# A change to a kernel

A Trainium2 kernel in raw Bass. Each change is traced through the code before it is run; then its result is given, and at the end why.

## The inputs

From the reference program:

~~~python
kernel_name = 'mk_audio_tower_d2_tok_audfeat1024_r4_02861c'
~~~

The reference program's inputs, by name, type and shape:

~~~text
x: float32 [4, 128, 750]
L0_tok_W: float32 [256, 128]
L0_tok_b: float32 [256]
L0_attn_Wq: float32 [256, 256]
L0_attn_bq: float32 [256]
L0_attn_Wk: float32 [256, 256]
L0_attn_bk: float32 [256]
L0_attn_Wv: float32 [256, 256]
L0_attn_bv: float32 [256]
L0_attn_Wo: float32 [256, 256]
L0_attn_bo: float32 [256]
L0_ffn_w_router: float32 [256, 8]
L0_ffn_fc1_w: float32 [8, 256, 512]
L0_ffn_fc2_w: float32 [8, 256, 256]
L0_ffn_gate_w: float32 [256, 512]
L0_ffn_up_w: float32 [256, 512]
L0_ffn_down_w: float32 [512, 256]
L1_attn_Wq: float32 [512, 256]
L1_attn_Wkv_down: float32 [64, 256]
L1_attn_Wk_up: float32 [512, 64]
L1_attn_Wv_up: float32 [512, 64]
L1_attn_Wo: float32 [256, 512]
L1_ffn_W_fc: float32 [1024, 256]
L1_ffn_ln_w: float32 [1024]
L1_ffn_ln_b: float32 [1024]
L1_ffn_W_proj: float32 [256, 1024]
~~~

## The kernel

This version passes the check below. Parts that the changes do not touch are left out, as marked.

~~~python
from contextlib import ExitStack
import numpy as np
import concourse.bass as bass
from concourse import mybir
F32 = mybir.dt.float32
F32R = mybir.dt.float32r
I32 = mybir.dt.int32
U32 = mybir.dt.uint32
ALU = mybir.AluOpType
ACT = mybir.ActivationFunctionType
AX = mybir.AxisListType
B, C, T, D = 4, 128, 750, 256
TT = 125
NT = T // TT
NG = B * NT
KD = D // 128
E, I, ISH = 8, 256, 512
# ... lines 18 to 24 left out
HALF = T // 2
# ... lines 26 to 36 left out
def build(nc, a, out, stop="F"):
    with ExitStack() as ctx:
# ... lines 39 to 56 left out
        xT = sb("xT", [128, KD, T])
# ... lines 58 to 71 left out
        fc1, fc2, gate, up, down, end = lay(
            late_at, ("fc1", [E, KD, 2 * I], F32), ("fc2", [E, KD, D], F32), ("gate", [KD, ISH], F32),
            ("up", [KD, ISH], F32), ("down", [ISH // 128, D], F32))
        assert end <= late_at + KB
        act_s, x_all, after_rows = lay(early_at, ("act_s", [ISH // 128, 2 * HALF], F32), ("x_all", [NG, D], F32))
        xT_late, end = lay(after_rows, ("xT_late", [KD, B * HALF], F32))
# ... lines 78 to 82 left out
        wq1, wk_up, wv_up, wo1, end = lay(
            early_at + 4 * 2 * HALF * ISH // 128, ("wq1", [LH, D], F32), ("wk_up", [LH, LAT], F32),
# ... lines 85 to 115 left out
        silu_s = sb("silu_s", [128, 2, HALF])
# ... lines 117 to 128 left out
        before = sb("before", [128, TT])
# ... lines 130 to 158 left out
        def bank(i, lo=0, hi=BANK, p0=0, p1=128):
            return PS[p0:p1, i * BANK + lo:i * BANK + hi]
# ... lines 161 to 178 left out
        gu_mm, silu_s_ready, act_s_ready, down_mm, h_shared = (sem("gu_mm"), sem("silu_s_ready"), sem("act_s_ready"),
                                                               sem("down_mm"), sem("h_shared"))
# ... lines 181 to 208 left out
        CUTS = ((0, HALF), (HALF, T))
# ... lines 210 to 216 left out
        def rsqrt(dve, var, y, e, t, seq, at, steps=None):
            for k in range(LN_CHAIN) if steps is None else steps:
                if k and steps is None:
                    dve.wait_ge(seq, at + k)
                if k == 0:
                    op = dve.tensor_scalar(e, var, LN_EPS, None, ALU.add)
                elif k == 1:
                    op = dve.tensor_scalar(y.bitcast(I32), e.bitcast(I32), 1, None, ALU.logical_shift_right)
                elif k == 2:
                    op = dve.tensor_scalar(y.bitcast(I32), y.bitcast(I32), -1.0, float(RSQRT_SEED), ALU.mult, ALU.add)
                elif k % 3 == 0:
                    op = dve.scalar_tensor_tensor(t, y, 0.5, y, ALU.mult, ALU.mult)
                elif k % 3 == 1:
                    op = dve.tensor_tensor(t, t, e, ALU.mult)
                else:
                    op = dve.scalar_tensor_tensor(y, t, 1.5, y, ALU.subtract, ALU.mult, reverse0=True)
                op.then_inc(seq, 1)
        LN_CALL = 2 * NT + LN_CHAIN
        R_CALL = 2 * NT + 3
        LNX_CALL = 6 + LN_CHAIN
        LNF_CALL = 9 + LN_CHAIN + 1
        def layernorm(dve, g0, at, times, n=NT, seq=ln_seq, ready=xn_ready):
            for t in range(n):
                dve.bn_stats(bn6[0:TT, t, :], h[0:TT, g0 + t, :]).then_inc(seq, 1)
            wait_apart(dve, "dve", seq, at + n, times)
            for t in range(n):
                dve.bn_aggr(mv[0:TT, t, :], bn6[0:TT, t, :]).then_inc(seq, 1)
            dve.wait_ge(seq, at + 2 * n)
            rsqrt(dve, mv[0:TT, 0:n, 1], yr[0:TT, 0:n], ve[0:TT, 0:n], yt[0:TT, 0:n], seq, at + 2 * n)
            dve.wait_ge(seq, at + 2 * n + LN_CHAIN)
            for t in range(n):
                dve.tensor_scalar(xn[0:TT, t, :], h[0:TT, g0 + t, :], mv[0:TT, t, 0:1], yr[0:TT, t:t + 1],
                                  ALU.subtract, ALU.mult).then_inc(ready, 1)
        block = ctx.enter_context(nc.Block())
        @block.sync
        def _(sp):
# ... lines 253 to 262 left out
            for w, n in ((gate, "gate"), (up, "up"), (down, "down")):
# ... lines 264 to 273 left out
            def load(j, p):
                sp.dma_start(xg[:, p, :], xs_dram[bass.ds(j * SLOT, SLOT), :]).then_inc(xg_loaded[p], 16)
            if stop != "A":
                sp.wait_ge(scattered, 16 * 2 * NG)
                sp.wait_ge(down_mm, NG)
# ... lines 279 to 285 left out
                with sp.Fori(1, NSLOT // 2) as i:
# ... lines 287 to 293 left out
            if stop == "F":
                with sp.Fori(0, NGR) as g:
                    sp.wait_ge(h_out, 3 * g + 3)
                    sp.dma_start(out.rearrange("b (t p) d -> p (b t) d", p=TT)[:, bass.ds(3 * g, 3), :],
                                 h[0:TT, bass.ds(3 * g, 3), :]).then_inc(stored, 16)
# ... lines 299 to 309 left out
        def _(pool):
# ... lines 311 to 331 left out
            with pool.Fori(0, B) as b:
                for t in range(NT):
                    pool.wait_ge(xn_ready, NT * b + t + 1)
                    pool.tensor_tensor(h[0:TT, b * NT + t, :], h[0:TT, b * NT + t, :], bo0[0:TT, :], ALU.add)\
# ... lines 336 to 338 left out
            with pool.Fori(0, B) as b:
# ... lines 340 to 345 left out
            for t in range(NG):
                for c in range(2):
                    pool.indirect_dma_start(
                        out=xs_dram[:, :], out_offset=bass.IndirectOffsetOnAxis(ap=row[0:TT, c, t:t + 1], axis=0),
# ... lines 350 to 352 left out
            def gather(b):
                for i in range(NT):
# ... lines 355 to 357 left out
                    for c in range(2):
                        pool.indirect_dma_start(
                            out=ring[0:TT, i, c, :], out_offset=None, in_=ys_dram[:, :],
                            in_offset=bass.IndirectOffsetOnAxis(ap=row[0:TT, c, t:t + 1], axis=0))\
# ... lines 362 to 373 left out
            def combine(b, i):
                t = b * NT + i
                pool.wait_ge(gathered[i], 32 * (b + 1))
                pool.tensor_tensor(ring[0:TT, i, :, :], ring[0:TT, i, :, :],
                                   share[0:TT, :, t:t + 1].to_broadcast([TT, 2, D]), ALU.mult).then_inc(rows_scaled, 1)
                pool.wait_ge(rows_scaled, t - NT + 1)
                for c in range(2):
                    if c:
                        pool.wait_ge(h_moe, 2 * t + 1)
                    pool.tensor_tensor(h[0:TT, t, :], ring[0:TT, i, c, :], h[0:TT, t, :], ALU.add).then_inc(h_moe, 1)
# ... lines 384 to 396 left out
            with pool.Fori(0, NG) as t:
                pool.wait_ge(fx_ready, t + 1)
                pool.tensor_tensor(h[0:TT, t, :], h[0:TT, t, :], b_out[0:TT, :], ALU.add).then_inc(h_biased2, 1)
            pool.wait_ge(passed["pool"], passes["pool"])
        @block.vector
        def _(dve):
            dve.memset(decay[:, :], 1.0 - ALPHA).then_inc(const_made, 1)
            dve.wait_ge(wA_loaded, WA)
            dve.tensor_scalar(bq0s[:, :], bq0[:, :], 1.0 / 16, None, ALU.mult).then_inc(const_made, 1)
# ... lines 406 to 408 left out
            def averages(b):
                ew, at = 6 * b, b % B
                dve.tensor_scalar(x_scaled[:, :], x_in[:, at, :], ALPHA / 2, None, ALU.mult).then_inc(ew_step, 1)
                dve.tensor_scalar(fwd[:, 0:1], x_in[:, at, 0:1], 0.5, None, ALU.mult).then_inc(ew_step, 1)
                dve.tensor_scalar(bwd[:, T - 1:T], x_in[:, at, T - 1:T], 0.5, None, ALU.mult).then_inc(ew_step, 1)
                dve.wait_ge(ew_step, ew + 3)
                dve.tensor_tensor_scan(fwd[:, 1:T], decay[:, 0:1].to_broadcast([128, T - 1]), x_scaled[:, 1:T],
                                       fwd[:, 0:1], ALU.mult, ALU.add).then_inc(ew_step, 1)
                dve.tensor_tensor_scan(bwd[:, T - 2::-1], decay[:, 0:1].to_broadcast([128, T - 1]),
                                       x_scaled[:, T - 2::-1], bwd[:, T - 1:T], ALU.mult, ALU.add).then_inc(ew_step, 1)
                dve.wait_ge(ew_step, ew + 5)
                dve.tensor_tensor(ewma[:, :], fwd[:, :], bwd[:, :], ALU.add).then_inc(ew_step, 1)
            def dve_tok(b, t, at):
                dve.wait_ge(tok_mm, NT * b + t + 1)
                dve.tensor_tensor(h[0:TT, b * NT + t, :], bank(at, 0, D, 0, TT), b_tok[0:TT, :], ALU.add)\
# ... lines 424 to 429 left out
            with dve.Fori(0, B) as b:
                averages(b + 1)
                for t in range(NT):
                    dve.wait_ge(v_mm, NT * b + t + 1)
                    dve.tensor_tensor(v0[0:TT, t, :], bank(t, 0, D, 0, TT), bv0[0:TT, :], ALU.add).then_inc(v_ready, 1)
                def dve_scores(i):
# ... lines 436 to 438 left out
                    dve.tensor_tensor(diag, diag, mask[0:TT, :], ALU.add).then_inc(s_masked, 1)
# ... lines 440 to 447 left out
                def dve_h(i):
                    dve.wait_ge(wo_mm, NT * b + i + 1)
                    dve.wait_ge(h_biased, NT * b + i + 1)
                    dve.tensor_tensor(h[0:TT, b * NT + i, :], bank(7, D, 2 * D, 0, TT), h[0:TT, b * NT + i, :],
                                      ALU.add).then_inc(h_attn, 1)
                dve_scores(0)
                dve_scores(1)
                for i in range(NT + 2):
# ... lines 456 to 472 left out
                    if i == 5:
# ... lines 474 to 477 left out
                        for t in range(NT):
                            dve.tensor_scalar(xn[0:TT, t, :], h[0:TT, (b + 1) * NT + t, :], mv[0:TT, t, 0:1],
                                              yr[0:TT, t:t + 1], ALU.subtract, ALU.mult).then_inc(xn_ready, 1)
            if stop == "A":
                return
            MB = ISH // 128
            def dve_act_s(c, half, m):
                dve.wait_ge(silu_s_ready, MB * c + m + 1)
                dve.tensor_tensor(act_s[:, m, half * HALF:(half + 1) * HALF], silu_s[:, m % 2, :],
                                  bank(2 * (m % 3) + 1, 0, HALF), ALU.mult).then_inc(act_s_ready, 1)
            def dve_h_shared(c, b, half):
                for t in range(3):
                    dve.wait_ge(down_mm, 3 * c + t + 1)
                    hh = h[0:TT, b * NT + half * 3 + t, :]
                    dve.tensor_tensor(hh, bank(6 + t % 2, 0, D, 0, TT), hh, ALU.add).then_inc(h_shared, 1)
# ... lines 493 to 495 left out
            with dve.Fori(0, B) as b:
# ... lines 497 to 504 left out
                for t in range(NT):
                    dve.max_index(top_i[0:TT, t, :], top[0:TT, t, :], logits[0:TT, t, :]).then_inc(routed, 1)
                dve.tensor_tensor(gap[0:TT, 0, bass.ds(b * NT, NT)], top[0:TT, :, 1], top[0:TT, :, 0], ALU.subtract)\
                    .then_inc(gap_ready, 1)
                dve.wait_ge(routed, r + 2 * NT)
                dve.tensor_copy(top_f[0:TT, :, :], top_i[0:TT, :, 0:2]).then_inc(routed, 1)
                dve.wait_ge(routed, r + 2 * NT + 1)
                for c in range(2):
                    dve.tensor_tensor(hot[0:TT, c, bass.ds(b * NT, NT), :],
                                      top_f[0:TT, :, c:c + 1].to_broadcast([TT, NT, E]),
                                      iota_e[0:TT, :].unsqueeze(1).to_broadcast([TT, NT, E]), ALU.is_equal)\
                        .then_inc(routed, 1)
                dve.wait_ge(routed, r + R_CALL)
                dve_act_s(b, 0, 0)
                at, nxt = LN_CALL * (B + 2 + b), (b + 1) % B * NT
                for t in range(NT):
                    dve.bn_stats(bn6[0:TT, t, :], h[0:TT, nxt + t, :]).then_inc(ln_seq, 1)
                dve_act_s(b, 0, 1)
                wait_apart(dve, "dve", ln_seq, at + NT, B)
                for t in range(NT):
                    dve.bn_aggr(mv[0:TT, t, :], bn6[0:TT, t, :]).then_inc(ln_seq, 1)
                dve.wait_ge(ln_seq, at + 2 * NT)
                rsqrt(dve, mv[0:TT, 0:NT, 1], yr[0:TT, 0:NT], ve[0:TT, 0:NT], yt[0:TT, 0:NT], ln_seq, at + 2 * NT)
                dve_act_s(b, 0, 2)
                dve.wait_ge(ln_seq, at + LN_CALL)
                dve.wait_ge(x_kept, NT * b + NT)
                for t in range(NT):
                    dve.tensor_scalar(xn[0:TT, t, :], h[0:TT, nxt + t, :], mv[0:TT, t, 0:1], yr[0:TT, t:t + 1],
                                      ALU.subtract, ALU.mult).then_inc(xn_ready, 1)
                    if t == 1:
                        dve_act_s(b, 0, 3)
                dve_h_shared(b, b, 0)
            steps = [0]
            def step(ins):
                steps[0] += 1
                ins.then_inc(rows_step, 1)
                dve.wait_ge(rows_step, steps[0])
            dve.tensor_tensor(hots[0:TT, :, :], hot[0:TT, 0, :, :], hot[0:TT, 1, :, :], ALU.add)\
                .then_inc(hots_ready, 1)
            dve.wait_ge(share_exp, 1)
            step(dve.tensor_scalar(gap[0:TT, 0, :], gap[0:TT, 1, :], 1.0, None, ALU.add))
            step(dve.reciprocal(share[0:TT, 0, 0:NG], gap[0:TT, 0, :]))
            step(dve.tensor_tensor(share[0:TT, 1, 0:NG], share[0:TT, 0, 0:NG], gap[0:TT, 1, :], ALU.mult))
            dve.wait_ge(rank_mm, 1)
            step(dve.tensor_copy(tot[0:TT, :, :], bank(7, 0, NG * E, 0, TT).rearrange("p (t e) -> p e t", e=E)))
            flat = lambda v: v[0:TT, :, :].rearrange("p e t -> p (e t)")
            step(dve.tensor_tensor_scan(flat(incl), flat(restart), flat(tot), 0.0, ALU.mult, ALU.add))
            step(dve.tensor_tensor(over[0:TT, :, :], incl[0:TT, :, NG - 1:NG].to_broadcast([TT, E, NG]),
                                   iota_c[0:TT, :].unsqueeze(1).to_broadcast([TT, E, NG]), ALU.is_gt))
            step(dve.tensor_reduce(n_slots[0:TT, :], over[0:TT, :, :], AX.X, ALU.add))
            step(dve.tensor_tensor_scan(slot_end[0:TT, :], ones[0:TT, 0:E], n_slots[0:TT, :], 0.0, ALU.mult, ALU.add))
            step(dve.tensor_tensor(slot_beg[0:TT, :], slot_end[0:TT, :], n_slots[0:TT, :], ALU.subtract))
            step(dve.tensor_tensor(incl[0:TT, :, :], incl[0:TT, :, :], tot[0:TT, :, :], ALU.subtract))
            step(dve.scalar_tensor_tensor(base[0:TT, :, :], slot_beg[0:TT, :].unsqueeze(2).to_broadcast([TT, E, NG]),
                                          float(SLOT), incl[0:TT, :, :], ALU.mult, ALU.add))
            step(dve.tensor_tensor(place[0:TT, :, :], bank(6, 0, NG * E, 0, TT).rearrange("p (t e) -> p t e", e=E),
                                   base[0:TT, :, :].rearrange("p e t -> p t e"), ALU.add))
            for c in range(2):
                step(dve.tensor_tensor(picked[0:TT, c, :, :], hot[0:TT, c, :, :], place[0:TT, :, :], ALU.mult))
                step(dve.tensor_reduce(row_f[0:TT, c, :], picked[0:TT, c, :, :], AX.X, ALU.add))
            dve.tensor_copy(row[0:TT, :, :], row_f[0:TT, :, :]).then_inc(rows_ready, 1)
            step(dve.tensor_tensor(ended[:, :, :], slot_end[0:1, :].unsqueeze(1).to_broadcast([1, NSLOT, E]),
# ... lines 567 to 576 stand in the diff
            def dve_uT(j, p):
                dve.wait_ge(u_turned, j + 1)
                dve.tensor_copy(uT[:, p, :, :], bank(4 + p, 0, KD * SLOT).rearrange("p (k q) -> p k q", k=KD))\
                    .then_inc(uT_ready, 1)
            dve_expert(0, 0)
            dve_uT(0, 0)
            dve_expert(1, 1)
            with dve.Fori(1, NSLOT // 2) as i:
                for p in range(2):
                    dve_uT(2 * i + p - 1, 1 - p)
                    dve_expert(2 * i + p, p)
            dve_uT(NSLOT - 1, 1)
            dve.wait_ge(wF_loaded, 4 * 16)
            for c, w in enumerate((wf_raw, wp_raw)):
                dve.tensor_reduce(absum[:, c:c + 1], w[:, :], AX.X, ALU.add, apply_absolute_value=True)\
                    .then_inc(absum_ready, 1)
            dve.wait_ge(gamma_mm, 1)
            half = 0.5 / (FH * D)
            dve.tensor_scalar(above[:, :], bank(7, 0, 2), half, GAMMA_EPS / 2, ALU.mult, ALU.add).then_inc(tern_step, 1)
            dve.wait_ge(tern_step, 1)
            dve.tensor_scalar(below[:, :], above[:, :], -1.0, None, ALU.mult).then_inc(tern_step, 1)
            negs = probs[:, :, :].rearrange("p a t -> p (a t)")[:, 0:FH]
            flat_f = w_f[:, :, :].rearrange("p k n -> p (k n)")
            flat_p = w_p[:, :, :].rearrange("p k n -> p (k n)")
            for n in range(4):
                c, lo = n // 2, n % 2 * FH
                w, q = (wf_raw, flat_f) if c == 0 else (wp_raw, flat_p)
                dve.wait_ge(tern_step, 2 + 2 * n)
                dve.tensor_scalar(negs, w[:, lo:lo + FH], below[:, c:c + 1], -1.0, ALU.is_lt, ALU.mult)\
                    .then_inc(tern_step, 1)
                dve.wait_ge(tern_step, 3 + 2 * n)
                dve.scalar_tensor_tensor(q[:, lo:lo + FH], w[:, lo:lo + FH], above[:, c:c + 1], negs,
                                         ALU.is_gt, ALU.add).then_inc(tern_step, 1)
            for t in range(NT):
                dve.wait_ge(gathered[t], 32)
                for c in range(2):
                    if c:
                        dve.wait_ge(h_moe, 2 * t + 1)
                    dve.scalar_tensor_tensor(h[0:TT, t, :], ring[0:TT, t, c, :], share[0:TT, c, t:t + 1],
                                             h[0:TT, t, :], ALU.mult, ALU.add).then_inc(h_moe, 1)
            dve.wait_ge(h_moe, 2 * NT)
            if stop == "M":
                return
            dve.sem_inc(o_ready, 1)
            dve.memset(o_T[:, :, :], 0.0).then_inc(o_zeroed, 1)
            def dve_k(b, c):
                lo, hi = CUTS[c]
                dve.wait_ge(kv_hi, 3 * b + c + 1)
                dve.tensor_tensor(k_lo[:, b % 2, lo:hi], bank(7, 0, hi - lo), k_hi[:, b % 2, lo:hi].bitcast(F32),
                                  ALU.subtract).then_inc(kv_ready, 1)
            def dve_v(b):
                dve.wait_ge(kv_hi, 3 * b + 3)
                dve.tensor_tensor(v_st[0:TT, :, LAT:2 * LAT],
                                  bank(7, 0, NT * LAT, 0, TT).rearrange("p (t l) -> p t l", l=LAT),
                                  v_st[0:TT, :, 0:LAT].bitcast(F32), ALU.subtract).then_inc(kv_ready, 1)
            def dve_q(b, p, c):
                lo, hi = CUTS[c]
                dve.wait_ge(q_hi, 4 * (PAIRS * b + p) + 2 * c + 2)
                for n in range(2):
                    own, other = ((0, 64), (64, 128))[::1 - 2 * n]
                    q = q_st[:, 2 * (p % 2) + n, lo:hi]
                    dve.tensor_tensor(q[other[0]:other[1], :], bank(7, 0, hi - lo, own[0], own[1]),
# ... lines 639 to 653 left out
            def dve_o(g):
                t, n = g % NT, g // NT % 2
                dve.wait_ge(pv1_mm, first + g + 1)
                dve.tensor_reduce(o_T[:, n, t * TT:(t + 1) * TT],
                                  bank(6, 0, 2 * TT).rearrange("p (a q) -> p q a", a=2), AX.X, ALU.add)\
                    .then_inc(o_ready, 1)
            def dve_out(slot, b, i, at=7):
                dve.wait_ge(out1_mm, NT * slot + i + 1)
                hh = h[0:TT, b * NT + i, :]
                dve.tensor_tensor(hh, bank(at, 0, D, 0, TT), hh, ALU.add).then_inc(h_lat, 1)
            def dve_ln(b, s):
                at = LN_CALL * (2 * B + 3 + b)
# ... lines 666 to 672 left out
                if s == STATS_AT[-1] + 1:
                    wait_apart(dve, "dve", ln_seq, at + NT, B)
                    for t in range(NT):
                        dve.bn_aggr(mv[0:TT, t, :], bn6[0:TT, t, :]).then_inc(ln_seq, 1)
                if s in CHAIN_AT:
                    for k in (2 * CHAIN_AT.index(s), 2 * CHAIN_AT.index(s) + 1):
                        dve.wait_ge(ln_seq, at + 2 * NT + k)
                        rsqrt(dve, mv[0:TT, 0:NT, 1], yr[0:TT, 0:NT], ve[0:TT, 0:NT], yt[0:TT, 0:NT], ln_seq,
                              at + 2 * NT, [k])
                if s in NORM_AT:
                    if s == NORM_AT[0]:
                        dve.wait_ge(ln_seq, at + LN_CALL)
                    t = 2 * NORM_AT.index(s)
                    for t in (t, t + 1):
                        dve.tensor_scalar(xn[0:TT, t, :], h[0:TT, nxt + t, :], mv[0:TT, t, 0:1], yr[0:TT, t:t + 1],
                                          ALU.subtract, ALU.mult).then_inc(xn_ready, 1)
# ... lines 689 to 703 left out
            with dve.Fori(0, B) as b:
# ... lines 705 to 734 left out
            def dve_x_part(g, f):
                at = LNX_CALL * g
# ... lines 737 to 739 left out
                elif f == 1:
                    wait_apart(dve, "dve", lnx_seq, at + 3, rounds(g))
                    for t in range(3):
                        dve.bn_aggr(mv[0:TT, t, :], bn6[0:TT, t, :]).then_inc(lnx_seq, 1)
                else:
                    for k in (2 * f - 4, 2 * f - 3):
                        dve.wait_ge(lnx_seq, at + 6 + k)
                        rsqrt(dve, mv[0:TT, 0:3, 1], yr[0:TT, 0:3], ve[0:TT, 0:3], yt[0:TT, 0:3], lnx_seq, at + 6, [k])
            def dve_x_norm(g):
                dve.wait_ge(lnx_seq, LNX_CALL * (g + 1))
                for t in range(3):
                    dve.tensor_scalar(xn[0:TT, t, :], h[0:TT, 3 * g + t, :], mv[0:TT, t, 0:1], yr[0:TT, t:t + 1],
                                      ALU.subtract, ALU.mult).then_inc(fx_ready, 1)
# ... lines 753 to 761 left out
            def dve_norm(g):
                at = LNF_CALL * g
                wait_apart(dve, "dve", lnf_seq, at + 6, rounds(g))
                for t in range(3):
                    dve.bn_aggr(mv_f[0:TT, t, :], bn_f[0:TT, t, :, :].rearrange("p c s -> p (c s)")).then_inc(lnf_seq, 1)
                dve.wait_ge(lnf_seq, at + 9)
                rsqrt(dve, mv_f[0:TT, :, 1], yr_f[0:TT, :], ve_f[0:TT, :], yt_f[0:TT, :], lnf_seq, at + 9)
                dve.wait_ge(lnf_seq, at + 9 + LN_CHAIN)
                dve.scalar_tensor_tensor(nm_f[0:TT, :], mv_f[0:TT, :, 0], -1.0, yr_f[0:TT, :], ALU.mult, ALU.mult)\
                    .then_inc(lnf_seq, 1)
            def dve_n_lo(g, f):
                dve.wait_ge(n_hi_ready, FB * g + f + 1)
                dve.scalar_tensor_tensor(n_lo[:, f, :], bank(f % 2, 0, GT), ln_w[:, f:f + 1],
                                         n_hi[:, f, :].bitcast(F32), ALU.mult, ALU.subtract).then_inc(n_split, 1)
            def dve_out(g, t):
                dve.wait_ge(proj_mm, 3 * g + t + 1)
                dve.wait_ge(h_biased2, 3 * g + t + 1)
                hh = h[0:TT, 3 * g + t, :]
                dve.tensor_tensor(hh, bank(6 + t % 2, 0, D, 0, TT), hh, ALU.add).then_inc(h_out, 1)
# ... lines 781 to 803 left out
            with dve.Fori(0, NGR // 2 - 1) as i:
# ... lines 805 to 807 left out
            dve_step(NGR - 1, 1, False, False)
            dve.wait_ge(passed["dve"], passes["dve"])
        @block.scalar
        def _(act):
            act.wait_ge(const_made, 2)
            act.wait_ge(wA_loaded, WA)
            def act_xT0(b):
                for t in range(NT):
                    act.wait_ge(xn_turned, NT * b + t + 1)
                    act.copy(xT[:, :, t * TT:(t + 1) * TT],
                             bank(t, 0, KD * TT).rearrange("p (k q) -> p k q", k=KD)).then_inc(xT_ready, 1)
            act_xT0(0)
            with act.Fori(0, B) as b:
                for j in range(8):
                    m, half, isk = j // 2 % 2, j % 2, j // 4
                    dst = (kT if isk else qT)[:, m, half * 375:(half + 1) * 375]
                    act.wait_ge(qk_mm, 8 * b + j + 1)
                    act.activation(dst, bank(j, 0, 375), ACT.Identity,
                                   bias=(bk0 if isk else bq0s)[:, m:m + 1], scale=1.0 if isk else 1.0 / 16)\
                        .then_inc(qk_ready, 1)
                def act_exp(i):
                    n, s = (i + 1) * TT, i % 2
                    act.wait_ge(max_ready, NT * b + i + 1)
                    act.activation(probs[0:TT, s, 0:n], bank(2 * s, 0, n, 0, TT), ACT.Exp,
                                   bias=negmax[0:TT, s:s + 1], scale=1.0, accum_out=rowsum[0:TT, s:s + 1])\
                        .then_inc(probs_ready, 1)
                def act_ctx(i):
                    act.wait_ge(pv_mm, NT * b + i + 1)
                    act.wait_ge(rinv_ready, NT * b + i + 1)
                    act.mul(ctxt[0:TT, :], bank(6, 0, D, 0, TT), rinv[0:TT, i % 4:i % 4 + 1]).then_inc(ctx_ready, 1)
                def act_ctxT(i):
                    act.wait_ge(ctx_turned, NT * b + i + 1)
                    act.copy(ctxT[:, :, :], bank(7, 0, KD * TT).rearrange("p (k q) -> p k q", k=KD))\
                        .then_inc(ctxT_ready, 1)
                act_exp(0)
                for i in range(NT + 2):
                    if i + 1 < NT:
                        act_exp(i + 1)
                    if i >= 2:
                        act_ctxT(i - 2)
                    if 1 <= i <= NT:
                        act_ctx(i - 1)
                    if i == NT:
                        act_xT0(b + 1)
            if stop == "A":
                return
            MB = ISH // 128
            def act_silu_s(c, m):
                act.wait_ge(gu_mm, MB * c + m + 1)
                if m >= 2:
                    act.wait_ge(act_s_ready, MB * c + m - 1)
                act.activation(silu_s[:, m % 2, :], bank(2 * (m % 3), 0, HALF), ACT.Silu).then_inc(silu_s_ready, 1)
            with act.Fori(0, B) as b:
                for t in range(NT):
                    act.wait_ge(xn_turned, NT * (b + 1) + NG + t + 1)
                    act.copy(xT[:, :, t * TT:(t + 1) * TT],
                             bank(t, 0, KD * TT).rearrange("p (k q) -> p k q", k=KD)).then_inc(xT_ready, 1)
                act_silu_s(b, 0)
                act.wait_ge(xT_ready, NT * (b + 1) + NG + NT)
                act.copy(xT_late[:, :, bass.ds(b * HALF, HALF)], xT[:, :, HALF:T]).then_inc(x_late, 1)
                for m in range(1, MB):
                    act_silu_s(b, m)
# ... lines 870 to 878 stand in the diff
                    .then_inc(xgT_ready, 1)
            def act_silu(j, p):
                act.wait_ge(fc1_mm, j + 1)
                act.activation(silu[:, p, :], bank(2 + p, 0, I), ACT.Silu).then_inc(silu_ready, 1)
            def act_y(j, p, wait):
                act.wait_ge(fc2_mm, j + 1)
                if wait:
                    act.wait_ge(y_stored[p], 8 * (j - p))
                act.copy(y_out[:, p, :], bank(6 + p, 0, D)).then_inc(y_ready, 1)
            def store_y(j, p):
                act.wait_ge(y_ready, j + 1)
                act.dma_start(ys_dram[bass.ds(j * SLOT, SLOT), :], y_out[:, p, :]).then_inc(y_stored[p], 16)
            act_xgT(0, 0)
            act_silu(0, 0)
            act_xgT(1, 1)
            act_silu(1, 1)
            act_xgT(2, 0)
            act_y(0, 0, False)
            act_silu(2, 0)
            store_y(0, 0)
            act_xgT(3, 1)
            act_y(1, 1, False)
            act_silu(3, 1)
            store_y(1, 1)
            with act.Fori(2, NSLOT // 2) as i:
                for p in range(2):
                    act_xgT(2 * i + p, p)
                    act_y(2 * i + p - 2, p, True)
                    act_silu(2 * i + p, p)
                    store_y(2 * i + p - 2, p)
            for p in range(2):
                act_y(NSLOT - 2 + p, p, True)
                store_y(NSLOT - 2 + p, p)
            if stop == "M":
                return
            act.wait_ge(w_mm, 1)
            for c in range(2):
                act.mul(w_qk[:, 2 * c:2 * c + 2, :, :],
                        bank(c).rearrange("p (n k m) -> p n k m", n=2, k=KD), HD ** -0.5).then_inc(w_folded, 1)
            for c in range(4):
                act.copy(w_vo[:, 2 * c:2 * c + 2, :], bank(2 + c).rearrange("p (n m) -> p n m", n=2))\
                    .then_inc(w_folded, 1)
            def act_xT1(b, t):
                act.wait_ge(xn_turned, NT * b + C_TURNED + t + 2)
                act.copy(xT[:, :, t * TT:(t + 2) * TT],
                         bank(7, 0, KD * 2 * TT).rearrange("p (k q) -> p k q", k=KD)).then_inc(xT_ready, 2)
            def act_k(b, c):
                lo, hi = CUTS[c]
                act.wait_ge(kv_mm, 3 * b + c + 1)
                act.copy(k_hi[:, b % 2, lo:hi], bank(7, 0, hi - lo)).then_inc(kv_hi, 1)
            def act_v(b):
                act.wait_ge(kv_mm, 3 * b + 3)
                act.copy(v_st[0:TT, :, 0:LAT], bank(7, 0, NT * LAT, 0, TT).rearrange("p (t l) -> p t l", l=LAT))\
                    .then_inc(kv_hi, 1)
            def act_q(b, p, c):
                lo, hi = CUTS[c]
                act.wait_ge(q_mm, 2 * (PAIRS * b + p) + c + 1)
                for n, (p0, p1) in enumerate(((0, 64), (64, 128))):
                    act.copy(q_st[p0:p1, 2 * (p % 2) + n, lo:hi], bank(7, 0, hi - lo, p0, p1)).then_inc(q_hi, 1)
            def act_exp1(g):
                act.wait_ge(max1_ready, first + g + 1)
# ... lines 940 to 965 left out
            with act.Fori(0, B) as b:
# ... lines 967 to 1015 left out
            with act.Fori(0, NGR // 2 - 1) as i:
# ... lines 1017 to 1021 left out
        def _(pe):
            pe.wait_ge(wA_loaded, WA)
            pe.wait_ge(ident_made, 4)
            def embed(t, at):
                pe.matmul(bank(at, 0, D, 0, TT), ewma[:, t * TT:(t + 1) * TT], w_tok[:, :],
# ... lines 1027 to 1038 left out
            with pe.Fori(0, B) as b:
                pe.wait_ge(xT_ready, NT * b + NT)
                for j in range(8):
                    m, half, w = j // 2 % 2, j % 2, (wk0 if j // 4 else wq0)
                    for k in range(KD):
                        mm = pe.matmul(bank(j, 0, 375), w[:, k, m * 128:(m + 1) * 128],
                                       xT[:, k, half * 375:(half + 1) * 375], start=k == 0, stop=k == KD - 1)
                    mm.then_inc(qk_mm, 1)
                for t in range(NT):
                    pe.wait_ge(qk_ready, 8 * b + t + 1)
                    for k in range(KD):
                        mm = pe.matmul(bank(t, 0, D, 0, TT), xT[:, k, t * TT:(t + 1) * TT], wv0[:, k, :],
                                       start=k == 0, stop=k == KD - 1)
                    mm.then_inc(v_mm, 1)
                pe.wait_ge(qk_ready, 8 * b + 8)
                pe.wait_ge(v_ready, NT * b + NT)
                def scores(i):
                    n, s = (i + 1) * TT, 2 * (i % 2)
                    if i >= 2:
                        pe.wait_ge(probs_ready, NT * b + i - 1)
                    for lo in range(0, n, BANK):
                        hi = min(n, lo + BANK)
                        for k in range(KD):
                            mm = pe.matmul(bank(s, lo, hi, 0, TT), qT[:, k, i * TT:(i + 1) * TT], kT[:, k, lo:hi],
                                           start=k == 0, stop=k == KD - 1)
                    mm.then_inc(s_mm, 1)
                def turn_probs(i):
                    pe.wait_ge(probs_ready, NT * b + i + 1)
                    if i >= 1:
                        pe.wait_ge(pT_ready, NT * b + i)
                    for k in range(i + 1):
                        mm = pe.transpose(bank(4, k * 128, k * 128 + TT, 0, TT),
                                          probs[0:TT, i % 2, k * TT:(k + 1) * TT], ident[0:TT, 0:TT])
                    mm.then_inc(p_turned, 1)
                def weigh_values(i):
                    pe.wait_ge(pT_ready, NT * b + i + 1)
                    for k in range(i + 1):
                        mm = pe.matmul(bank(6, 0, D, 0, TT), pT[0:TT, i % 2, k, :], v0[0:TT, k, :],
                                       start=k == 0, stop=k == i)
                    mm.then_inc(pv_mm, 1)
                def turn_ctx(i):
                    pe.wait_ge(ctx_ready, NT * b + i + 1)
                    if i >= 1:
                        pe.wait_ge(h_attn, NT * b + i)
                    for k in range(KD):
                        mm = pe.transpose(bank(7, k * TT, (k + 1) * TT), ctxt[0:TT, k * 128:(k + 1) * 128],
                                          ident[0:TT, 0:TT])
                    mm.then_inc(ctx_turned, 1)
                def project(i):
                    pe.wait_ge(ctxT_ready, NT * b + i + 1)
                    for k in range(KD):
                        mm = pe.matmul(bank(7, D, 2 * D, 0, TT), ctxT[:, k, :], wo0[:, k, :],
                                       start=k == 0, stop=k == KD - 1)
                    mm.then_inc(wo_mm, 1)
                scores(0)
                scores(1)
                for i in range(NT + 2):
                    if i < NT:
                        turn_probs(i)
                    if i + 2 < NT:
                        scores(i + 2)
                    if i >= 2:
                        turn_ctx(i - 2)
                    if 1 <= i <= NT:
                        weigh_values(i - 1)
                    if i < 3:
                        pe.wait_ge(ew_step, 6 * (b + 2))
                        for t in (2 * i, 2 * i + 1):
                            if t:
                                pe.wait_ge(h_tok, NT * (b + 1) + t)
                            embed(t, 5)
                    if i >= 2:
                        project(i - 2)
                    if i == NT:
                        turn_x0(b + 1)
                pe.wait_ge(h_attn, NT * b + NT)
# ... lines 1115 to 1128 stand in the diff
                for t in range(3):
                    if t == 2:
                        pe.wait_ge(h_shared, 3 * c + 1)
                    for m in range(MB):
                        mm = pe.matmul(bank(6 + t % 2, 0, D, 0, TT),
                                       act_s[:, m, half * HALF + t * TT:half * HALF + (t + 1) * TT], down[:, m, :],
                                       start=m == 0, stop=m == MB - 1)
                    mm.then_inc(down_mm, 1)
                pe.wait_ge(h_shared, 3 * c + 3)
            pe.wait_ge(wM_loaded, 6 * 16)
            pe.wait_ge(h_attn, NG)
            with pe.Fori(0, B) as b:
                for t in range(NT):
                    pe.wait_ge(xn_ready, NT * (b + 1) + NG + t + 1)
                    for k in range(KD):
                        mm = pe.transpose(bank(t, k * TT, (k + 1) * TT), xn[0:TT, t, k * 128:(k + 1) * 128],
                                          ident[0:TT, 0:TT])
                    mm.then_inc(xn_turned, 1)
                pe.wait_ge(xT_ready, NT * (b + 1) + NG + NT)
                for t in range(NT):
                    for k in range(KD):
# ... lines 1150 to 1156 stand in the diff
            pe.wait_ge(consts_m, 8)
# ... lines 1158 to 1168 stand in the diff
                    mm = pe.transpose(bank(p, k * SLOT, (k + 1) * SLOT), xg[:, p, k * 128:(k + 1) * 128], ident[:, :])
                mm.then_inc(xg_turned, 1)
            def turn_u(j, p):
                pe.wait_ge(u_ready, j + 1)
                for k in range(KD):
                    mm = pe.transpose(bank(4 + p, k * SLOT, (k + 1) * SLOT), u[:, p, k * 128:(k + 1) * 128], ident[:, :])
                mm.then_inc(u_turned, 1)
            def first(j, p, e):
                pe.wait_ge(xgT_ready, j + 1)
                for k in range(KD):
                    mm = pe.matmul(bank(2 + p, 0, 2 * I), xgT[:, p, k, :], fc1[:, e, k, :],
                                   start=k == 0, stop=k == KD - 1)
                mm.then_inc(fc1_mm, 1)
            def second(j, p, e, wait=True):
                pe.wait_ge(uT_ready, j + 1)
                if wait:
                    pe.wait_ge(y_ready, j - 1)
                for k in range(KD):
                    mm = pe.matmul(bank(6 + p, 0, D), uT[:, p, k, :], fc2[:, e, k, :],
                                   start=k == 0, stop=k == KD - 1)
                mm.then_inc(fc2_mm, 1)
            def expert_of(j):
                return pe.value_load(slot_e[0:1, bass.ds(j, 1)], min_val=0, max_val=E - 1)
            pe.wait_ge(rows_ready, 2)
            turn_x(0, 0)
            first(0, 0, expert_of(0))
            turn_x(1, 1)
            turn_u(0, 0)
            first(1, 1, expert_of(1))
            turn_x(2, 0)
            second(0, 0, expert_of(0), False)
            turn_u(1, 1)
            first(2, 0, expert_of(2))
            turn_x(3, 1)
            second(1, 1, expert_of(1), False)
            turn_u(2, 0)
            first(3, 1, expert_of(3))
            with pe.Fori(2, NSLOT // 2) as i:
                for p in range(2):
                    j = 2 * i + p
                    e_second, e_first = expert_of(j - 2), expert_of(j)
                    turn_x(j, p)
                    second(j - 2, p, e_second)
                    turn_u(j - 1, 1 - p)
                    first(j, p, e_first)
            second(NSLOT - 2, 0, expert_of(NSLOT - 2))
            turn_u(NSLOT - 1, 1)
            second(NSLOT - 1, 1, expert_of(NSLOT - 1))
            pe.wait_ge(absum_ready, 2)
            pe.wait_ge(y_ready, NSLOT)
            pe.matmul(bank(7, 0, 2), ones[:, :], absum[:, :], start=True, stop=True).then_inc(gamma_mm, 1)
            pe.wait_ge(tern_step, 1)
            if stop == "M":
                return
            pe.wait_ge(wC_loaded, 7 * 16)
            pe.wait_ge(y_ready, NSLOT)
            for n in range(LH):
                for k in range(KD):
                    col = (n // 2 * KD + k) * 128 + n % 2 * LAT
                    pe.matmul(bank(0, col, col + LAT), wq1[0:HD, n, k * 128:(k + 1) * 128], wk_up[0:HD, n, :],
                              start=True, stop=True)
                mm = pe.matmul(bank(2 + n // 2, n % 2 * D, (n % 2 + 1) * D), wv_up[0:HD, n, :], wo1[0:HD, n, :],
# ... lines 1231 to 1240 left out
            def keys(b, c):
                lo, hi = CUTS[c]
                for k in range(KD):
                    mm = pe.matmul(bank(7, 0, hi - lo), w_kv[:, k, :], xT[:, k, lo:hi], start=k == 0, stop=k == KD - 1)
                mm.then_inc(kv_mm, 1)
            def values():
                for t in range(NT):
                    for k in range(KD):
                        mm = pe.matmul(bank(7, t * LAT, (t + 1) * LAT, 0, TT), xT[:, k, t * TT:(t + 1) * TT],
                                       w_kv[:, k, 0:LAT], start=k == 0, stop=k == KD - 1)
                mm.then_inc(kv_mm, 1)
            def queries(b, p, c):
# ... lines 1253 to 1255 left out
                for k in range(KD):
                    mm = pe.matmul(bank(7, 0, hi - lo), w_qp[:, k, :], xT[:, k, lo:hi], start=k == 0, stop=k == KD - 1)
# ... lines 1258 to 1286 left out
            def project1(p, i, at=7):
                for n in range(2):
                    mm = pe.matmul(bank(at, 0, D, 0, TT), o_T[:, n, i * TT:(i + 1) * TT],
# ... lines 1290 to 1327 left out
            with pe.Fori(0, B) as b:
# ... lines 1329 to 1414 left out
            def step3(g, p, more=True, more2=True, first=False):
                if more:
                    pe.wait_ge(x_split, KD * g + 2 * KD)
                for f in range(FB):
                    turn_n(g, p, f)
                    if more and f < 6:
                        fc(g + 1, 1 - p, *divmod(f, 2))
# ... lines 1422 to 1434 left out
            with pe.Fori(1, NGR // 2 - 1) as i:
# ... lines 1436 to 1439 left out
def layout(x, L0_tok_W, L0_tok_b, L0_attn_Wq, L0_attn_bq, L0_attn_Wk, L0_attn_bk, L0_attn_Wv, L0_attn_bv, L0_attn_Wo,
# ... lines 1441 to 1446 left out
    arrays = dict(
        x=x, tok_wT=np.asarray(L0_tok_W).T, tok_b=L0_tok_b, wq0=kp(L0_attn_Wq), wk0=kp(L0_attn_Wk), wv0=kp(L0_attn_Wv),
        wo0=kp(L0_attn_Wo), bq0=cols(L0_attn_bq), bk0=cols(L0_attn_bk), bv0=L0_attn_bv, bo0=L0_attn_bo,
        router=kp(L0_ffn_w_router), fc1=kp(L0_ffn_fc1_w), fc2=kp(L0_ffn_fc2_w), gate=kp(L0_ffn_gate_w), up=kp(L0_ffn_up_w),
        down=kp(L0_ffn_down_w), wq1=heads(L1_attn_Wq), wkvdT=kp(np.asarray(L1_attn_Wkv_down).T), wk_up=heads(L1_attn_Wk_up),
# ... lines 1452 to 1465 left out
~~~

## The check

Each version is built for the chip and then run in the instruction-level simulator with its race detector on. The run must end, and the outputs must be finite and agree with the reference within bounds. A version can fail by a data race, a semaphore race, a deadlock, NaN or inf, wrong values, a read of memory that it has not written, or a refusal by the build. The simulator fills memory that was never written with NaN and refuses most reads of bytes that still belong to an earlier tile. The race detector takes semaphore waits and drains, with what follows from them, as order. Queue order serves between TensorE's matmuls and transposes, except in the row-tile case below; on another engine it does not order a compute instruction's write after an earlier compute instruction's read, whatever the distance. It also counts as data races, when nothing orders them, two engines on one PSUM bank and 32-partition quadrant, reads included; two matmuls from different row tiles of one tiling mode into one bank and quadrant; and two Pool instructions in which different Q7 cores both read or both write the same 16 partitions, the cores being counted from each operand's start partition. A wait on an engine's compute instruction covers its earlier compute instructions. Most reads of SBUF or PSUM bytes last written under another tensor's name are refused, padding included.

## Change 1, to the kernel above

~~~diff
--- before.py
+++ after.py
@@ -567,10 +567,20 @@
                                    iota_j[0:1, :].unsqueeze(2).to_broadcast([1, NSLOT, E]), ALU.is_le))
             step(dve.tensor_reduce(slot_e_f[:, :], ended[:, :, :], AX.X, ALU.add))
             dve.tensor_scalar(slot_e[:, :], slot_e_f[:, :], float(E - 1), None, ALU.min).then_inc(rows_ready, 1)
-            with dve.Fori(0, B) as b:
-                for m in range(MB):
-                    dve_act_s(b + B, 1, m)
-                dve_h_shared(b + B, b, 1)
+            def dve_h_late(b):
+                for t in range(3):
+                    n = 3 * b + t
+                    dve.wait_ge(down_mm, 3 * B + n + 1)
+                    hh = h[0:TT, b * NT + 3 + t, :]
+                    dve.tensor_tensor(hh, bank(6 + n % 2, 0, D, 0, TT), hh, ALU.add).then_inc(h_shared, 1)
+            for n in range(MB * B):
+                b, m = divmod(n, MB)
+                dve.wait_ge(silu_s_ready, MB * B + n + 1)
+                dve.tensor_tensor(act_s[:, m, b % 2 * HALF:(b % 2 + 1) * HALF], silu_s[:, n % 2, :],
+                                  bank(2 * (n % 3) + 1, 0, HALF), ALU.mult).then_inc(act_s_ready, 1)
+                if b and m == 0:
+                    dve_h_late(b - 1)
+            dve_h_late(B - 1)
             def dve_expert(j, p):
                 dve.wait_ge(silu_ready, j + 1)
                 dve.tensor_tensor(u[:, p, :], silu[:, p, :], bank(2 + p, I, 2 * I), ALU.mult).then_inc(u_ready, 1)
@@ -870,9 +880,11 @@
                 act.wait_ge(x_late, b + 1)
             act.wait_ge(gap_ready, B)
             act.activation(gap[0:TT, 1, :], gap[0:TT, 0, :], ACT.Exp).then_inc(share_exp, 1)
-            with act.Fori(B, 2 * B) as c:
-                for m in range(MB):
-                    act_silu_s(c, m)
+            for n in range(MB * B):
+                act.wait_ge(gu_mm, MB * B + n + 1)
+                if n >= 2:
+                    act.wait_ge(act_s_ready, MB * B + n - 1)
+                act.activation(silu_s[:, n % 2, :], bank(2 * (n % 3), 0, HALF), ACT.Silu).then_inc(silu_s_ready, 1)
             def act_xgT(j, p):
                 act.wait_ge(xg_turned, j + 1)
                 act.copy(xgT[:, p, :, :], bank(p, 0, KD * SLOT).rearrange("p (k q) -> p k q", k=KD))\
@@ -1115,14 +1127,14 @@
             if stop == "A":
                 return
             MB = ISH // 128
-            def gate_up(c, rows):
+            def gate_up(c):
                 for m in range(MB):
                     if m >= 3:
                         pe.wait_ge(act_s_ready, MB * c + m - 2)
                     for w, o in ((gate, 0), (up, 1)):
                         for k in range(KD):
                             mm = pe.matmul(bank(2 * (m % 3) + o, 0, HALF), w[:, k, m * 128:(m + 1) * 128],
-                                           rows(k), start=k == 0, stop=k == KD - 1)
+                                           xT[:, k, 0:HALF], start=k == 0, stop=k == KD - 1)
                     mm.then_inc(gu_mm, 1)
             def down_s(c, half):
                 pe.wait_ge(act_s_ready, MB * c + MB)
@@ -1150,7 +1162,7 @@
                         mm = pe.matmul(bank(6, t * E, (t + 1) * E, 0, TT), xT[:, k, t * TT:(t + 1) * TT],
                                        router[:, k, :], start=k == 0, stop=k == KD - 1)
                 mm.then_inc(router_mm, 1)
-                gate_up(b, lambda k: xT[:, k, 0:HALF])
+                gate_up(b)
                 pe.wait_ge(logits_ready, b + 1)
                 down_s(b, 0)
             pe.wait_ge(hots_ready, 1)
@@ -1158,11 +1170,32 @@
             flat = hots[0:TT, :, :].rearrange("p t e -> p (t e)")
             pe.matmul(bank(6, 0, NG * E, 0, TT), before[0:TT, :], flat, start=True, stop=True)
             pe.matmul(bank(7, 0, NG * E, 0, TT), ones[0:TT, 0:TT], flat, start=True, stop=True).then_inc(rank_mm, 1)
+            def down_late(b):
+                pe.wait_ge(act_s_ready, MB * (B + b + 1))
+                for t in range(3):
+                    n = 3 * b + t
+                    if n >= 2:
+                        pe.wait_ge(h_shared, 3 * B + n - 1)
+                    at = b % 2 * HALF + t * TT
+                    for m in range(MB):
+                        mm = pe.matmul(bank(6 + n % 2, 0, D, 0, TT), act_s[:, m, at:at + TT], down[:, m, :],
+                                       start=m == 0, stop=m == MB - 1)
+                    mm.then_inc(down_mm, 1)
             pe.wait_ge(rows_ready, 1)
             pe.wait_ge(x_late, B)
-            with pe.Fori(0, B) as b:
-                gate_up(b + B, lambda k: xT_late[:, k, bass.ds(b * HALF, HALF)])
-                down_s(b + B, 1)
+            for n in range(MB * B):
+                b, m = divmod(n, MB)
+                if n >= 3:
+                    pe.wait_ge(act_s_ready, MB * B + n - 2)
+                for w, o in ((gate, 0), (up, 1)):
+                    for k in range(KD):
+                        mm = pe.matmul(bank(2 * (n % 3) + o, 0, HALF), w[:, k, m * 128:(m + 1) * 128],
+                                       xT_late[:, k, b * HALF:(b + 1) * HALF], start=k == 0, stop=k == KD - 1)
+                mm.then_inc(gu_mm, 1)
+                if b and m == 0:
+                    down_late(b - 1)
+            down_late(B - 1)
+            pe.wait_ge(h_shared, 6 * B)
             def turn_x(j, p):
                 pe.wait_ge(xg_loaded[p], 8 * (j - p) + 16)
                 for k in range(KD):
~~~

### Trace

1. Hunks in order.
- DVE late phase: the `Fori` over `dve_act_s(b + B, 1, m)` becomes a static run n = 0..15. It touches `act_s` half `b % 2`, `silu_s[:, n % 2, :]`, up banks `2 * (n % 3) + 1`, `silu_s_ready` and `act_s_ready`. `dve_h_late` touches banks 6 and 7, `h`, `down_mm` and `h_shared`.
- ACT late phase: static n = 0..15 with gate banks `2 * (n % 3)`, `silu_s`, `gu_mm` and `act_s_ready`.
- PE `gate_up`: the `rows` argument is replaced by `xT[:, k, 0:HALF]`.
- PE call site: `gate_up(b)`.
- PE late phase: `down_late` plus a static loop over `xT_late`, banks 0 to 7, `gu_mm`, `down_mm`, and a final wait on `h_shared`.

2. Constants: MB = 512/128 = 4, B = 4, NT = 6, NG = 24, HALF = 375, TT = 125. After the first phase, which runs c = 0..3, the counts are gu_mm 16, silu_s_ready 16, act_s_ready 16, down_mm 12 and h_shared 12. Late item n raises the first three to 17+n, and late down tile n raises the last two to 13+n.

3. `gate_up(b)` in the first phase: the old lambda gave exactly `xT[:, k, 0:HALF]`. The waits and banks stay as they were; of the two printed callers this one is updated, and the late phase's is replaced by the static loop. Nothing changes there.

4. PE gate/up writes. Do they overwrite a bank still being read? n = 0, 1, 2 write banks 0-1, 2-3 and 4-5 with no new wait. The previous readers are first-phase products and silus. `down_s(3, 0)` had waited `act_s_ready` for MB*3+MB = 16, and each product waits `silu_s_ready`, so both readers are done. n = 3 reuses banks 0-1 and waits for 16+1 = 17, which is product 0. n = 8 reuses banks 4-5 (8 % 3 = 2) and waits for 22, which is product 5, their previous user. n = 15 uses banks 0-1 and waits for 29, product 12. Product k follows silu k, so the gate bank is released too.

5. ACT `silu_s`. n = 0 and 1 have no slot wait. Slots 0 and 1 were last read by first-phase products 14 and 15. ACT waits `gu_mm` for 17 and 18, increments PE issues only after its `act_s_ready` wait for 16, so order follows. n = 2 waits for 16+1 = 17, product 0, on slot 0. n = 9 waits for 24, product 7, on slot 1. n = 15 waits for 30, product 13, slot 1. Parity and count agree.

6. DVE products. Product n waits `silu_s_ready` for 17+n. Does that also cover the up bank? Silu n waits `gu_mm` for 17+n, and that increment sits on the last up matmul, after all gate matmuls. The bank is complete. The operands are one PSUM tensor and one SBUF tensor with an SBUF result, so the two-PSUM-inputs warning in the Trainium skill's PSUM page is not met.

7. `act_s` halves. The old late phase used only half 1; b = 0 and 2 now write half 0. At n = 0 the last reader of half 0 is `down_s(3, 0)`. `dve_h_shared(3, 3, 0)` ends with a `down_mm` wait for 12, which covers all its matmuls. At n = 4 half 1 is written for the first time. `wq1` begins at `early_at + 4 * 2 * HALF * ISH // 128`, 12000 bytes in, just past the four 750-element float rows, and `x_all` also follows `act_s`, so the printed layout puts neither on half 1 or half 0. Any further overlay lies in left-out lines.

8. Reuse inside the late phase: n = 8 (b = 2, half 0) overwrites what `down_late(0)` reads. At n = 4 DVE ran `dve_h_late(0)`, whose last wait is down_mm 12+2+1 = 15, the final tile of `down_late(0)`. So n = 8 is ordered. n = 12 (half 1) follows `dve_h_late(1)`, issued after product 8, with down_mm 18. Products 5 to 7 and 9 to 11 write the half not being read or are ahead of any reader of it.

9. Does `down_late` read complete products? `down_late(0)` waits `act_s_ready` for 20, products 0 to 3. `down_late(2)` waits for 28, products 8 to 11, half 0. `down_late(3)` waits for 32, half 1. Both sides use offset `b % 2 * HALF`, and the tiles cover 0 to 375.

10. Banks 6 and 7. Late tiles 0 and 1 have no `h_shared` wait. The earlier DVE readers are `tot` (bank 7) and `place` (bank 6), each in a `step` before `rows_ready` 1, which PE waits for. Tile 2 (bank 6) waits for 12+1 = 13, tile 0 added. Tile 3 (b = 1, t = 0, bank 7) waits for 14, tile 1 added. Tile 11 (bank 7) waits for 22, tile 9. DVE uses the same `3 * b + t` parity. While DVE adds from one bank PE writes the other, so no bank is shared.

11. Can the engines block one another? PE order: gate/up 0 to 4, down 0, gate/up 5 to 8, down 1, and so on. DVE order: products 0 to 4, adds 0, products 5 to 8, adds 1. `down_late(0)` needs products 0 to 3, whose inputs were issued before it. Product 4 needs gu_mm 21, issued before `down_late(0)`. Adds 0 need down_mm 13 to 15; tile 2 needs only the first add. PE's n = 5 wait is 19, already due. ACT needs only gate/up matmuls and products two back. The last round, b = 3, has products 12 to 15 after their gate/up work, then `down_late(3)` and `dve_h_late(3)`. No cycle appears.

12. `h` values: `h[0:TT, b * NT + 3 + t, :]` is the old `half * 3 + t` with half 1. Each tile is added once. Earlier DVE reads of `h`, including the wrapped `bn_stats` at b = 3, precede many `step` waits on later DVE instructions, which order them. The columns `b * HALF:(b + 1) * HALF` of `xT_late` match what ACT copied, and `x_late` is waited for up to B.

13. Exit. The removed `down_s` waits ended at h_shared 3*7+3 = 24; the new one waits for 6*B = 24. Then `turn_x(0, 0)` writes bank 0, last used by late n = 15; act_s_ready 32 was waited for in `down_late(3)`. Banks 2 to 5 are free by the same wait, and 6 and 7 by h_shared 24. SP's `down_mm` wait for NG = 24 is still reached, only by the last late tile.

14. Names: new loops bind plain integers, `b`, `m` and `n` on DVE and PE and `n` on ACT. Closures over the attention loop's `b` have already been called, and later loops rebind `b`. Each semaphore that the new loops increment keeps a single incrementing engine. The matmuls are 375 and 256 columns wide, each within a 512-word bank.

15. Weighing: no fault was found. The riskiest new access is the alternating write of `act_s` half 0 at n = 8 over data read by `down_late(0)`; `dve.wait_ge(down_mm, 3 * B + n + 1)` inside `dve_h_late(0)` closes it at 15. The remaining doubt is an unseen overlay of half 0 of `act_s`. The forecast is that the version passes.

Verdict before the run: it passes the check (chance of passing: 93 in 100).

### Result

The version passed the check.

## Why change 1 passed

A near version deadlocked:

~~~text
DeadlockException: Deadlock detected!
simulate(): machine quiescent with 52 timeline(s) still parked — deadlock:
  core 0 I-1616: parked on SemWait { wait: SyncWait { sync_type: semaphore, id: 146, ant_name: Some("silu_s_ready"), wait_mode: sem_ge_imm, wait_value: Some(22), wait_reg: None }, receive_overhead_ns: 7 }
  core 0 I-186: parked on SemWait { wait: SyncWait { sync_type: semaphore, id: 148, ant_name: Some("down_mm"), wait_mode: sem_ge_imm, wait_value: Some(24), wait_reg: None }, receive_overhead_ns: 0 }
[cut]
~~~

From that version to this one:

~~~diff
--- before.py
+++ after.py
@@ -579,5 +579,5 @@
                 dve.tensor_tensor(act_s[:, m, b % 2 * HALF:(b % 2 + 1) * HALF], silu_s[:, n % 2, :],
                                   bank(2 * (n % 3) + 1, 0, HALF), ALU.mult).then_inc(act_s_ready, 1)
-                if b and m == 1:
+                if b and m == 0:
                     dve_h_late(b - 1)
             dve_h_late(B - 1)
~~~

The easiest place to break is where DVE's adds sit between its products. PE issues `down_late(b - 1)` right after gate/up item 4b, and tile 2 of `down_late(0)` waits `pe.wait_ge(h_shared, 3 * B + n - 1)`, 13. That value comes from the first add of `dve_h_late(0)`. With `if b and m == 0:` DVE issues that add after product 4, which needs `gu_mm` 21, and PE issued item 4 before the down matmuls.

The near version tested `m == 1`, so product 5 stood before the adds. Product 5 waits `silu_s_ready` for 16 + 5 + 1 = 22, the first parked wait in the message. Silu 5 needs `gu_mm` 22, whose matmuls PE issues only after `down_late(0)`. PE is stopped there for `h_shared` 13, which DVE has not reached. The PE link is read from the code, because the message is cut. The parked wait for `down_mm` 24 is a consequence: SP waits `NG`.

The deciding rule comes from the code: each engine passes its waits in program order, so an add that releases PE must not follow a product fed by PE's later work. Reuse of `act_s` half 0 at n = 8 is held by the `down_mm` wait for 15 in `dve_h_late(0)`.

On a chip. No chip run of this version is shown, and a pass in the simulator leaves that open.

The trace in hindsight. The forecast was right. Step 11 decided it: product 4 needs `gu_mm` 21, issued before `down_late(0)`, and tile 2 needs only the first add. It did not say that one more product ahead of the adds closes a cycle; the near run shows that. The recounts agree: PE's n = 5 wait is 19, `down_late(2)` waits for 28, tile 11 waits for 22, and the exit value is 24. Step 7 left open an overlay of `act_s` half 0 in left-out lines; the pass shows none that the check could catch.

To carry over. When a loop is restructured so that one engine's work for round b - 1 is placed inside round b, check on both engines after which item it stands: the consumer's release must not follow an item that the producer issues only after waiting for that release.
